# Layer 1 as split float32r matmuls in batch-major form with a turn stage, streamed W_top1 pieces, ScalarE-built one-hot chunks, and a new split of fill emptying between engines

A Trainium2 kernel in raw Bass, reviewed for correctness before it was run.

## The reference

~~~python
import numpy as np
import jax
import jax.numpy as jnp
def _softmax(x, axis=-1):
    return jax.nn.softmax(x, axis=axis)
def _gelu(x):
    return jax.nn.gelu(x, approximate=True)
def _silu(x):
    return jax.nn.silu(x)
def _sigmoid(x):
    return jax.nn.sigmoid(x)
def _layernorm(x, axis=-1, eps=1e-05):
    m = jnp.mean(x, axis=axis, keepdims=True)
    v = jnp.var(x, axis=axis, keepdims=True)
    return (x - m) / jnp.sqrt(v + eps)
def _scatter_add(tgt, idx, src, axis=0):
    return tgt.at[idx].add(src)
def _segment_sum(src, seg, n):
    return jax.ops.segment_sum(src, seg, n)
kernel_name = 'mk_dlrm_tower_d1_rec_r8_40e70d'
def setup_inputs(seed: int=0):
    np.random.seed(seed)
    _w = jnp.asarray
    def _rec_inputs():
        import jax
        import jax.numpy as jnp
        _tk = jax.random.key(seed)
        ids = jnp.stack([jax.random.randint(jax.random.fold_in(_tk, 200 + f), (512,), 0, v, jnp.int32) for f, v in enumerate([1000, 125000, 12500, 1250, 1000, 1000, 1250, 1000, 12500, 1250, 12500, 12500, 1250, 1250, 1250, 1000, 1000, 1000, 12500, 12500, 12500, 1000, 1000, 1000, 1000, 1000])], axis=1)
        tbl_0 = 0.05 * jax.random.normal(jax.random.fold_in(_tk, 500 + 0), (1000, 128), jnp.float32)
        tbl_1 = 0.05 * jax.random.normal(jax.random.fold_in(_tk, 500 + 1), (125000, 128), jnp.float32)
        tbl_2 = 0.05 * jax.random.normal(jax.random.fold_in(_tk, 500 + 2), (12500, 128), jnp.float32)
        tbl_3 = 0.05 * jax.random.normal(jax.random.fold_in(_tk, 500 + 3), (1250, 128), jnp.float32)
        tbl_4 = 0.05 * jax.random.normal(jax.random.fold_in(_tk, 500 + 4), (1000, 128), jnp.float32)
        tbl_5 = 0.05 * jax.random.normal(jax.random.fold_in(_tk, 500 + 5), (1000, 128), jnp.float32)
        tbl_6 = 0.05 * jax.random.normal(jax.random.fold_in(_tk, 500 + 6), (1250, 128), jnp.float32)
        tbl_7 = 0.05 * jax.random.normal(jax.random.fold_in(_tk, 500 + 7), (1000, 128), jnp.float32)
        tbl_8 = 0.05 * jax.random.normal(jax.random.fold_in(_tk, 500 + 8), (12500, 128), jnp.float32)
        tbl_9 = 0.05 * jax.random.normal(jax.random.fold_in(_tk, 500 + 9), (1250, 128), jnp.float32)
        tbl_10 = 0.05 * jax.random.normal(jax.random.fold_in(_tk, 500 + 10), (12500, 128), jnp.float32)
        tbl_11 = 0.05 * jax.random.normal(jax.random.fold_in(_tk, 500 + 11), (12500, 128), jnp.float32)
        tbl_12 = 0.05 * jax.random.normal(jax.random.fold_in(_tk, 500 + 12), (1250, 128), jnp.float32)
        tbl_13 = 0.05 * jax.random.normal(jax.random.fold_in(_tk, 500 + 13), (1250, 128), jnp.float32)
        tbl_14 = 0.05 * jax.random.normal(jax.random.fold_in(_tk, 500 + 14), (1250, 128), jnp.float32)
        tbl_15 = 0.05 * jax.random.normal(jax.random.fold_in(_tk, 500 + 15), (1000, 128), jnp.float32)
        tbl_16 = 0.05 * jax.random.normal(jax.random.fold_in(_tk, 500 + 16), (1000, 128), jnp.float32)
        tbl_17 = 0.05 * jax.random.normal(jax.random.fold_in(_tk, 500 + 17), (1000, 128), jnp.float32)
        tbl_18 = 0.05 * jax.random.normal(jax.random.fold_in(_tk, 500 + 18), (12500, 128), jnp.float32)
        tbl_19 = 0.05 * jax.random.normal(jax.random.fold_in(_tk, 500 + 19), (12500, 128), jnp.float32)
        tbl_20 = 0.05 * jax.random.normal(jax.random.fold_in(_tk, 500 + 20), (12500, 128), jnp.float32)
        tbl_21 = 0.05 * jax.random.normal(jax.random.fold_in(_tk, 500 + 21), (1000, 128), jnp.float32)
        tbl_22 = 0.05 * jax.random.normal(jax.random.fold_in(_tk, 500 + 22), (1000, 128), jnp.float32)
        tbl_23 = 0.05 * jax.random.normal(jax.random.fold_in(_tk, 500 + 23), (1000, 128), jnp.float32)
        tbl_24 = 0.05 * jax.random.normal(jax.random.fold_in(_tk, 500 + 24), (1000, 128), jnp.float32)
        tbl_25 = 0.05 * jax.random.normal(jax.random.fold_in(_tk, 500 + 25), (1000, 128), jnp.float32)
        _rk = jax.random.fold_in(_tk, 7)
        r_bottom_output = -0.000520686 + 1.00062 * jax.random.normal(jax.random.fold_in(_rk, 101), (512, 128), jnp.float32)
        W_top1 = 0.0456912 * jax.random.normal(jax.random.fold_in(_tk, 801), (479, 512), jnp.float32)
        W_top2 = 0.0441942 * jax.random.normal(jax.random.fold_in(_tk, 802), (512, 256), jnp.float32)
        W_top3 = 0.0625 * jax.random.normal(jax.random.fold_in(_tk, 803), (256, 1), jnp.float32)
        b_top1 = jnp.zeros((512,), jnp.float32)
        b_top2 = jnp.zeros((256,), jnp.float32)
        return (r_bottom_output, ids, tbl_0, tbl_1, tbl_2, tbl_3, tbl_4, tbl_5, tbl_6, tbl_7, tbl_8, tbl_9, tbl_10, tbl_11, tbl_12, tbl_13, tbl_14, tbl_15, tbl_16, tbl_17, tbl_18, tbl_19, tbl_20, tbl_21, tbl_22, tbl_23, tbl_24, tbl_25, W_top1, b_top1, W_top2, b_top2, W_top3)
    r_bottom_output, ids, tbl_0, tbl_1, tbl_2, tbl_3, tbl_4, tbl_5, tbl_6, tbl_7, tbl_8, tbl_9, tbl_10, tbl_11, tbl_12, tbl_13, tbl_14, tbl_15, tbl_16, tbl_17, tbl_18, tbl_19, tbl_20, tbl_21, tbl_22, tbl_23, tbl_24, tbl_25, W_top1, b_top1, W_top2, b_top2, W_top3 = _rec_inputs()
    def _L0_rec_setup():
        import jax, jax.numpy as jnp
        import numpy as np
        NUM_FEATURES = 27
        _TRIU_I, _TRIU_J = np.triu_indices(NUM_FEATURES, k=1)
        key = jax.random.key(seed)
        k1, k2 = jax.random.split(key)
        bottom_output = jax.random.normal(k1, (2048, 128), dtype=jnp.float32)
        embeddings = jax.random.normal(k2, (2048, 26, 128), dtype=jnp.float32)
        return {'bottom_output': bottom_output, 'embeddings': embeddings}
    _L0_rec_all = _L0_rec_setup()
    _L0_rec_in = {k: v for k, v in _L0_rec_all.items() if k in ()}
    del _L0_rec_all
    return {'r_bottom_output': r_bottom_output, 'ids': ids, 'tbl_0': tbl_0, 'tbl_1': tbl_1, 'tbl_2': tbl_2, 'tbl_3': tbl_3, 'tbl_4': tbl_4, 'tbl_5': tbl_5, 'tbl_6': tbl_6, 'tbl_7': tbl_7, 'tbl_8': tbl_8, 'tbl_9': tbl_9, 'tbl_10': tbl_10, 'tbl_11': tbl_11, 'tbl_12': tbl_12, 'tbl_13': tbl_13, 'tbl_14': tbl_14, 'tbl_15': tbl_15, 'tbl_16': tbl_16, 'tbl_17': tbl_17, 'tbl_18': tbl_18, 'tbl_19': tbl_19, 'tbl_20': tbl_20, 'tbl_21': tbl_21, 'tbl_22': tbl_22, 'tbl_23': tbl_23, 'tbl_24': tbl_24, 'tbl_25': tbl_25, 'W_top1': W_top1, 'b_top1': b_top1, 'W_top2': W_top2, 'b_top2': b_top2, 'W_top3': W_top3}
def reference(r_bottom_output, ids, tbl_0, tbl_1, tbl_2, tbl_3, tbl_4, tbl_5, tbl_6, tbl_7, tbl_8, tbl_9, tbl_10, tbl_11, tbl_12, tbl_13, tbl_14, tbl_15, tbl_16, tbl_17, tbl_18, tbl_19, tbl_20, tbl_21, tbl_22, tbl_23, tbl_24, tbl_25, W_top1, b_top1, W_top2, b_top2, W_top3):
    import jax
    import jax.numpy as jnp
    def _L0_rec_ref(bottom_output, embeddings):
        import jax, jax.numpy as jnp
        import numpy as np
        NUM_FEATURES = 27
        _TRIU_I, _TRIU_J = np.triu_indices(NUM_FEATURES, k=1)
        all_emb = jnp.concatenate([bottom_output[:, None, :], embeddings], axis=1)
        gram = jnp.einsum('bfd,bgd->bfg', all_emb, all_emb)
        return gram[:, _TRIU_I, _TRIU_J]
    e = jnp.stack([tbl_0[ids[:, 0]], tbl_1[ids[:, 1]], tbl_2[ids[:, 2]], tbl_3[ids[:, 3]], tbl_4[ids[:, 4]], tbl_5[ids[:, 5]], tbl_6[ids[:, 6]], tbl_7[ids[:, 7]], tbl_8[ids[:, 8]], tbl_9[ids[:, 9]], tbl_10[ids[:, 10]], tbl_11[ids[:, 11]], tbl_12[ids[:, 12]], tbl_13[ids[:, 13]], tbl_14[ids[:, 14]], tbl_15[ids[:, 15]], tbl_16[ids[:, 16]], tbl_17[ids[:, 17]], tbl_18[ids[:, 18]], tbl_19[ids[:, 19]], tbl_20[ids[:, 20]], tbl_21[ids[:, 21]], tbl_22[ids[:, 22]], tbl_23[ids[:, 23]], tbl_24[ids[:, 24]], tbl_25[ids[:, 25]]], axis=1)
    z = _L0_rec_ref(r_bottom_output, e)
    z = z.reshape(z.shape[0], -1)
    h = jnp.concatenate([z, r_bottom_output], axis=1)
    h = jnp.maximum(h @ W_top1 + b_top1, 0.0)
    h = jnp.maximum(h @ W_top2 + b_top2, 0.0)
    y = h @ W_top3
    return y
_drawn_inputs = setup_inputs
def setup_inputs(seed=0):
    import zlib
    import numpy as np
    out = dict(_drawn_inputs(seed))
    spreads = {'b_top1': (0.0, 0.1), 'b_top2': (0.0, 0.1)}
    factors = {}
    for name, (base, spread) in spreads.items():
        noise = np.random.default_rng([zlib.crc32(name.encode()), seed]).standard_normal(out[name].shape)
        drawn = base * np.exp(spread * noise) if base else spread * noise
        out[name] = jnp.asarray(drawn.astype(out[name].dtype))
    for name, factor in factors.items():
        out[name] = (out[name] * factor).astype(out[name].dtype)
    return out
~~~

## The kernel before

This version passed the check below.

~~~python
from contextlib import ExitStack
import concourse.bass as bass
from concourse import mybir
F32 = mybir.dt.float32
F32R = mybir.dt.float32r
I32 = mybir.dt.int32
ALU = mybir.AluOpType
ACT = mybir.ActivationFunctionType
P = 128
BATCH = 512
TILES = BATCH // P
D = 128
TABLE_ROWS = [1000, 125000, 12500, 1250, 1000, 1000, 1250, 1000, 12500, 1250, 12500, 12500, 1250,
              1250, 1250, 1000, 1000, 1000, 12500, 12500, 12500, 1000, 1000, 1000, 1000, 1000]
TABLES = len(TABLE_ROWS)
FEATURES = TABLES + 1
HIDDEN1, HIDDEN2 = 512, 256
ROWS, CHUNKS = 1000, 8
SPREAD = ROWS // CHUNKS
ONE_HOT = [f for f in range(TABLES) if TABLE_ROWS[f] == ROWS][:8]
GATHERED = [f for f in range(TABLES) if f not in ONE_HOT]
POSITIONS = [0] + [f + 1 for f in ONE_HOT] + [f + 1 for f in GATHERED]
FIRST_GATHERED = 1 + len(ONE_HOT)
PER_FILL = 4
GROUPS = [range(i, min(i + PER_FILL, len(GATHERED))) for i in range(0, len(GATHERED), PER_FILL)]
CLASSES = 4
CLASS = P // CLASSES
Z_CHUNKS = -(-FEATURES // CLASSES)
FILL_BANKS = 3
HALF = P // 2
def order_of_work():
    items = [("bottom",), ("one_hot", 0), ("one_hot", 1)]
    items_of_tile = lambda t: [("group", t, k) for k in range(len(GROUPS))]
    waiting = [("one_hot", n) for n in range(2, len(ONE_HOT))]
    for t in range(TILES):
        if t > 0:
            waiting += [("gram", t - 1), ("layer1", t - 1), ("layer2", t - 1), ("layer3", t - 1)]
        for item in items_of_tile(t):
            items.append(item)
            if waiting:
                items.append(waiting.pop(0))
    t = TILES - 1
    return items + waiting + [("gram", t), ("layer1", t), ("layer2", t), ("layer3", t)]
WORK = order_of_work()
FILLS = [w for w in WORK if w[0] in ("bottom", "one_hot", "group")]
def fills_of(engine, before):
    return (before + 1 - engine) // 2
def looked_up(n):
    return FILLS.index(("one_hot", n)) + 1
def build(nc, bottom, ids, ids_by_table, tables, w1_pairs, w1, w2, b2, w3, out):
    with ExitStack() as ctx:
        def sb(name, shape, dt=F32):
            return ctx.enter_context(nc.sbuf_tensor(name, shape, dt))
        def ps(name, shape):
            return ctx.enter_context(nc.psum_tensor(name, shape, F32))
        def sem(name):
            return ctx.enter_context(nc.semaphore(name))
        ids_sb = sb("ids_sb", [P, TILES, TABLES], I32)
        bottom_sb = sb("bottom_sb", [P, TILES, D])
        rows_sb = sb("rows_sb", [P, TILES, len(GATHERED), D])
        feat = sb("feat", [P, BATCH, FEATURES])
        z = sb("z", [P, 2, Z_CHUNKS, P])
        w1p_sb = sb("w1p_sb", [P, Z_CHUNKS, HIDDEN1])
        w1b_sb = sb("w1b_sb", [P, HIDDEN1])
        w2_sb = sb("w2_sb", [P, HIDDEN1 // P, HIDDEN2])
        w3_sb = sb("w3_sb", [P, HIDDEN2 // P])
        b2_sb = sb("b2_sb", [P, HIDDEN2 // P])
        h1 = sb("h1", [P, HIDDEN1 // P, P])
        h2 = sb("h2", [P, HIDDEN2 // P, P])
        y_sb = sb("y_sb", [P, TILES])
        identity = sb("identity", [P, P])
        row_number_i = sb("row_number_i", [P, CHUNKS], I32)
        row_number = sb("row_number", [P, CHUNKS])
        ids_bc = sb("ids_bc", [P, len(ONE_HOT), BATCH], I32)
        table_sb = sb("table_sb", [P, 2, CHUNKS, D])
        table_hi = sb("table_hi", [P, 2, CHUNKS, D], F32R)
        table_lo = sb("table_lo", [P, 2, CHUNKS, D], F32R)
        one_hot = sb("one_hot", [P, 2, CHUNKS, BATCH], F32R)
        fill_ps = [ps(f"fill_ps{i}", [P, BATCH]) for i in range(FILL_BANKS)]
        gram_ps = ps("gram_ps", [P, CLASS, CLASS])
        h1_ps = ps("h1_ps", [P, HIDDEN1 // P, P])
        h2_bank = [ps("h2_ps0", [P, BATCH]), ps("h2_ps1", [P, BATCH])]
        h2_ps = [bank[:, 0:P] for bank in h2_bank]
        y_ps = h2_bank[0][:, P:P + TILES]
        ids_loaded = sem("ids_loaded")
        bottom_loaded = sem("bottom_loaded")
        ids_bc_loaded = sem("ids_bc_loaded")
        table_loaded = [sem(f"table_loaded{i}") for i in range(2)]
        weights_loaded = sem("weights_loaded")
        gathered = [[sem(f"gathered{t}_{k}") for k in range(len(GROUPS))] for t in range(TILES)]
        cleared = sem("cleared")
        identity_ready = sem("identity_ready")
        iota_ready = sem("iota_ready")
        row_number_ready = sem("row_number_ready")
        hi_ready = sem("hi_ready")
        lo_ready = sem("lo_ready")
        one_hot_ready = sem("one_hot_ready")
        z_preset = sem("z_preset")
        filled = sem("filled")
        emptied = [sem("emptied_by_vector"), sem("emptied_by_scalar")]
        gram_done = sem("gram_done")
        z_ready = [sem("z_ready_vector"), sem("z_ready_scalar")]
        layer1_done = sem("layer1_done")
        h1_ready = [sem("h1_ready_vector"), sem("h1_ready_scalar")]
        layer2_done = sem("layer2_done")
        h2_ready = [sem("h2_ready_vector"), sem("h2_ready_scalar")]
        layer3_done = sem("layer3_done")
        y_ready = sem("y_ready")
        stored = sem("stored")
        block = ctx.enter_context(nc.Block())
        @block.sync
        def _(sp):
            sp.dma_start(ids_sb[:], ids.rearrange("(p t) f -> p t f", t=TILES)).then_inc(ids_loaded, 16)
            def load_table(n):
                src = tables[ONE_HOT[n]].rearrange("(p c) d -> p c d", c=CHUNKS)
                most = SPREAD // 16 * 16
                sp.dma_start(table_sb[0:most, n % 2], src[0:most]).then_inc(table_loaded[n % 2], 16)
                sp.dma_start(table_sb[most:SPREAD, n % 2], src[most:SPREAD]).then_inc(table_loaded[n % 2], 16)
            for n, f in enumerate(ONE_HOT):
                sp.dma_start(ids_bc[:, n], ids_by_table[f:f + 1, :].to_broadcast([P, BATCH])).then_inc(ids_bc_loaded, 16)
                if n < 2:
                    load_table(n)
            sp.dma_start(bottom_sb[:], bottom.rearrange("(p t) d -> p t d", t=TILES)).then_inc(bottom_loaded, 16)
            for n in range(2, len(ONE_HOT)):
                sp.wait_ge(lo_ready, n - 1)
                load_table(n)
            sp.dma_start(w1p_sb[:], w1_pairs).then_inc(weights_loaded, 16)
            sp.dma_start(w1b_sb[:], w1[w1.shape[0] - D:, :]).then_inc(weights_loaded, 16)
            sp.dma_start(w2_sb[:], w2.rearrange("(c p) m -> p c m", p=P)).then_inc(weights_loaded, 16)
            sp.dma_start(w3_sb[:], w3.rearrange("(p c) o -> p (c o)", p=P)).then_inc(weights_loaded, 16)
            sp.dma_start(b2_sb[:], b2.rearrange("(p c) -> p c", p=P)).then_inc(weights_loaded, 16)
            sp.wait_ge(y_ready, 1)
            sp.dma_start(out.rearrange("(p t) o -> p (t o)", t=TILES), y_sb[:]).then_inc(stored, 16)
            sp.wait_ge(stored, 16)
        @block.gpsimd
        def _(pool):
            pool.memset(identity[:], 0.0).then_inc(cleared, 1)
            pool.iota(row_number_i[:], pattern=[[1, CHUNKS]], base=0, channel_multiplier=CHUNKS).then_inc(iota_ready, 1)
            pool.wait_ge(cleared, 1)
            pool.affine_select(out=identity[:], in_=identity[:], compare_op=ALU.not_equal, fill=1.0, base=0,
                               pattern=[[-1, P]], channel_multiplier=1).then_inc(identity_ready, 1)
            pool.wait_ge(ids_loaded, 16)
            for t in range(TILES):
                for k, group in enumerate(GROUPS):
                    for i in group:
                        f = GATHERED[i]
                        pool.indirect_dma_start(
                            rows_sb[:, t, i, :], None, tables[f],
                            bass.IndirectOffsetOnAxis(ap=ids_sb[:, t, f:f + 1], axis=0),
                        ).then_inc(gathered[t][k], 16)
        def copy_on(engine):
            return nc.vector.tensor_copy if engine == 0 else nc.scalar.copy
        def empty_fill(eng, engine, n):
            bank = fill_ps[n % FILL_BANKS]
            eng.wait_ge(filled, n + 1)
            item = FILLS[n]
            if item[0] == "bottom":
                src = bank[:].rearrange("d (t p) -> d p t", t=TILES)
                dst = feat[:, :, 0].rearrange("d (p t) -> d p t", t=TILES)
            elif item[0] == "one_hot":
                src, dst = bank[:], feat[:, :, 1 + item[1]]
            else:
                _, t, k = item
                count, first = len(GROUPS[k]), FIRST_GATHERED + GROUPS[k][0]
                src = bank[:, 0:count * P].rearrange("d (i p) -> d p i", i=count)
                dst = feat[:, t::TILES, first:first + count]
            copy_on(engine)(dst, src).then_inc(emptied[engine], 1)
        def empty_gram(eng, engine, t):
            eng.wait_ge(gram_done, t + 1)
            if t >= 2:
                eng.wait_ge(layer1_done, t - 1)
            for j in range(CLASSES):
                if j // 2 != engine:
                    continue
                for c in range(CLASSES):
                    chunks = len(range(c, FEATURES, CLASSES))
                    src = gram_ps[CLASS * j:CLASS * j + FEATURES, :, c:FEATURES:CLASSES]
                    dst = z[CLASS * c:CLASS * c + FEATURES, t % 2, 0:chunks, CLASS * j:CLASS * (j + 1)]
                    last = copy_on(engine)(dst, src.rearrange("f s g -> f g s"))
            last.then_inc(z_ready[engine], 1)
        @block.vector
        def _(dve):
            nc.vector.memset(z[:], 1.0).then_inc(z_preset, 1)
            dve.wait_ge(iota_ready, 1)
            nc.vector.tensor_copy(row_number[:], row_number_i[:]).then_inc(row_number_ready, 1)
            dve.wait_ge(row_number_ready, 1)
            def make_one_hot(n):
                dve.wait_ge(ids_bc_loaded, 16 * len(ONE_HOT))
                if n >= 2:
                    dve.wait_ge(filled, looked_up(n - 2))
                for c in range(CHUNKS):
                    last = nc.vector.tensor_scalar(one_hot[0:SPREAD, n % 2, c], ids_bc[0:SPREAD, n],
                                                   row_number[0:SPREAD, c:c + 1], None, ALU.is_equal)
                last.then_inc(one_hot_ready, 1)
                dve.wait_ge(hi_ready, n + 1)
                nc.vector.tensor_tensor(table_lo[0:SPREAD, n % 2], table_sb[0:SPREAD, n % 2],
                                        table_hi[0:SPREAD, n % 2].bitcast(F32), ALU.subtract).then_inc(lo_ready, 1)
            make_one_hot(0)
            make_one_hot(1)
            for item in WORK:
                if item in FILLS:
                    n = FILLS.index(item)
                    if n % 2 == 0:
                        empty_fill(dve, 0, n)
                    if item[0] == "one_hot" and item[1] + 2 < len(ONE_HOT):
                        make_one_hot(item[1] + 2)
                elif item[0] == "gram":
                    if item[1] == 0:
                        dve.wait_ge(z_preset, 1)
                    empty_gram(dve, 0, item[1])
                elif item[0] == "layer1":
                    dve.wait_ge(layer1_done, item[1] + 1)
                    nc.vector.tensor_scalar_max(h1[0:HALF], h1_ps[0:HALF], 0.0).then_inc(h1_ready[0], 1)
                elif item[0] == "layer2":
                    dve.wait_ge(layer2_done, item[1] + 1)
                    nc.vector.tensor_scalar(h2[:, 0], h2_ps[0], b2_sb[:, 0:1], 0.0, ALU.add, ALU.max).then_inc(h2_ready[0], 1)
            dve.wait_ge(layer3_done, 1)
            nc.vector.tensor_copy(y_sb[:], y_ps).then_inc(y_ready, 1)
        @block.scalar
        def _(act):
            def split_table(n):
                act.wait_ge(table_loaded[n % 2], 32 * (n // 2 + 1))
                if n >= 2:
                    act.wait_ge(filled, looked_up(n - 2))
                nc.scalar.copy(table_hi[0:SPREAD, n % 2], table_sb[0:SPREAD, n % 2]).then_inc(hi_ready, 1)
            split_table(0)
            split_table(1)
            for item in WORK:
                if item in FILLS:
                    n = FILLS.index(item)
                    if n % 2 == 1:
                        empty_fill(act, 1, n)
                    if item[0] == "one_hot" and item[1] + 2 < len(ONE_HOT):
                        split_table(item[1] + 2)
                elif item[0] == "gram":
                    if item[1] == 0:
                        act.wait_ge(z_preset, 1)
                    empty_gram(act, 1, item[1])
                elif item[0] == "layer1":
                    act.wait_ge(layer1_done, item[1] + 1)
                    nc.scalar.activation(h1[HALF:P], h1_ps[HALF:P], ACT.Relu).then_inc(h1_ready[1], 1)
                elif item[0] == "layer2":
                    act.wait_ge(layer2_done, item[1] + 1)
                    nc.scalar.activation(h2[:, 1], h2_ps[1], ACT.Relu, bias=b2_sb[:, 1:2]).then_inc(h2_ready[1], 1)
        @block.tensor
        def _(pe):
            def bank_free(n):
                m = n - FILL_BANKS
                if m >= 0:
                    pe.wait_ge(emptied[m % 2], fills_of(m % 2, m + 1))
            def all_emptied(n):
                for engine in (0, 1):
                    pe.wait_ge(emptied[engine], fills_of(engine, n))
            def fill(n):
                item = FILLS[n]
                bank = fill_ps[n % FILL_BANKS]
                bank_free(n)
                if item[0] == "bottom":
                    pe.wait_ge(identity_ready, 1)
                    pe.wait_ge(bottom_loaded, 16)
                    for t in range(TILES):
                        last = nc.tensor.transpose(bank[:, t * P:(t + 1) * P], bottom_sb[:, t], identity[:])
                    last.then_inc(filled, 1)
                elif item[0] == "group":
                    _, t, k = item
                    pe.wait_ge(gathered[t][k], 16 * len(GROUPS[k]))
                    for at, i in enumerate(GROUPS[k]):
                        last = nc.tensor.transpose(bank[:, at * P:(at + 1) * P], rows_sb[:, t, i], identity[:])
                    last.then_inc(filled, 1)
                else:
                    m = item[1]
                    pe.wait_ge(one_hot_ready, m + 1)
                    pe.wait_ge(lo_ready, m + 1)
                    for c in range(CHUNKS):
                        for part in (table_hi, table_lo):
                            last = nc.tensor.matmul(bank[:], part[0:SPREAD, m % 2, c], one_hot[0:SPREAD, m % 2, c],
                                                    start=(c == 0 and part is table_hi),
                                                    stop=(c == CHUNKS - 1 and part is table_lo))
                    last.then_inc(filled, 1)
            def gram(t, fills_before):
                all_emptied(fills_before)
                if t >= 1:
                    for engine in (0, 1):
                        pe.wait_ge(z_ready[engine], t)
                for s in range(CLASS):
                    for j in range(CLASSES):
                        e = feat[:, TILES * (CLASS * j + s) + t, :]
                        last = nc.tensor.matmul(gram_ps[CLASS * j:CLASS * j + FEATURES, s, 0:FEATURES], e, e,
                                                start=True, stop=True)
                last.then_inc(gram_done, 1)
            def layer1(t):
                if t == 0:
                    pe.wait_ge(weights_loaded, 16 * 5)
                for engine in (0, 1):
                    pe.wait_ge(z_ready[engine], t + 1)
                for nb in range(HIDDEN1 // P):
                    cols = slice(nb * P, (nb + 1) * P)
                    nc.tensor.matmul(h1_ps[:, nb], w1b_sb[:, cols], feat[:, t::TILES, 0], start=True, stop=False)
                    for g in range(Z_CHUNKS):
                        last = nc.tensor.matmul(h1_ps[:, nb], w1p_sb[:, g, cols], z[:, t % 2, g],
                                                start=False, stop=(g == Z_CHUNKS - 1))
                last.then_inc(layer1_done, 1)
            def layer2(t):
                for engine in (0, 1):
                    pe.wait_ge(h1_ready[engine], t + 1)
                for mb in range(HIDDEN2 // P):
                    for nb in range(HIDDEN1 // P):
                        last = nc.tensor.matmul(h2_ps[mb], w2_sb[:, nb, mb::HIDDEN2 // P], h1[:, nb],
                                                start=(nb == 0), stop=(nb == HIDDEN1 // P - 1))
                last.then_inc(layer2_done, 1)
            def layer3(t):
                for engine in (0, 1):
                    pe.wait_ge(h2_ready[engine], t + 1)
                for mb in range(HIDDEN2 // P):
                    last = nc.tensor.matmul(y_ps[:, t:t + 1], h2[:, mb], w3_sb[:, mb:mb + 1],
                                            start=(mb == 0), stop=(mb == HIDDEN2 // P - 1))
                if t == TILES - 1:
                    last.then_inc(layer3_done, 1)
            fills = 0
            for item in WORK:
                if item in FILLS:
                    fill(fills)
                    fills += 1
                elif item[0] == "gram":
                    gram(item[1], fills)
                elif item[0] == "layer1":
                    layer1(item[1])
                elif item[0] == "layer2":
                    layer2(item[1])
                else:
                    layer3(item[1])
def kernel(**inputs):
    import numpy as np
    import concourse.bacc as bacc
    from concourse.bass_utils import run_bass_kernel_spmd
    nc = bacc.Bacc("TRN2", target_bir_lowering=False, num_devices=1)
    arrays = {}
    def give(name, a):
        a = np.ascontiguousarray(a)
        arrays[name] = a
        return nc.dram_tensor(name, a.shape, mybir.dt.from_np(a.dtype), kind="ExternalInput").ap()
    w1 = np.asarray(inputs["W_top1"])
    pair = np.zeros((FEATURES, FEATURES), np.int64)
    pair[np.triu_indices(FEATURES, k=1)] = np.arange(FEATURES * (FEATURES - 1) // 2)
    pairs = np.zeros((P, Z_CHUNKS, HIDDEN1), w1.dtype)
    for j in range(FEATURES):
        for i in range(j):
            lo, hi = sorted((POSITIONS[i], POSITIONS[j]))
            pairs[CLASS * (j % CLASSES) + i, j // CLASSES] = w1[pair[lo, hi]]
    pairs[FEATURES, 0] = np.asarray(inputs["b_top1"])
    ids = np.asarray(inputs["ids"])
    out = nc.dram_tensor("y", (BATCH, 1), F32, kind="ExternalOutput").ap()
    build(nc, give("bottom", inputs["r_bottom_output"]), give("ids", ids), give("ids_by_table", ids.T),
          [give(f"tbl_{f}", inputs[f"tbl_{f}"]) for f in range(TABLES)], give("w1_pairs", pairs), give("w1", w1),
          give("w2", inputs["W_top2"]), give("b2", inputs["b_top2"]), give("w3", inputs["W_top3"]), out)
    return run_bass_kernel_spmd(nc, [arrays], core_ids=[0]).results[0]["y"]
~~~

## The change

The change moves layer 1 from fp32 matmuls to three float32r products (hi·hi, hi·lo, lo·hi) with the batch on the output partitions, then transposes h1 through a new "turn" fill. W_top1 is packed on the host into eight chunks, streamed in pieces of two and split into hi and lo parts on chip. ScalarE builds two of the eight one-hot chunks as relu(1 − |id − row|). It also empties every early fill bank, so that VectorE is free for one-hot and splitting work, and buffers such as `rows_sb`, `ids_bc` and `z` are shrunk to make room.

~~~diff
--- before.py
+++ after.py
@@ -26,29 +26,35 @@
 CLASSES = 4
 CLASS = P // CLASSES
 Z_CHUNKS = -(-FEATURES // CLASSES)
 FILL_BANKS = 3
+W1_CHUNKS = Z_CHUNKS + 1
+W1_PIECE = 2
+W1_PIECES = W1_CHUNKS // W1_PIECE
+BY_SCALAR = (3, 7)
 HALF = P // 2
 def order_of_work():
     items = [("bottom",), ("one_hot", 0), ("one_hot", 1)]
-    items_of_tile = lambda t: [("group", t, k) for k in range(len(GROUPS))]
     waiting = [("one_hot", n) for n in range(2, len(ONE_HOT))]
     for t in range(TILES):
         if t > 0:
-            waiting += [("gram", t - 1), ("layer1", t - 1), ("layer2", t - 1), ("layer3", t - 1)]
-        for item in items_of_tile(t):
-            items.append(item)
-            if waiting:
-                items.append(waiting.pop(0))
-    t = TILES - 1
-    return items + waiting + [("gram", t), ("layer1", t), ("layer2", t), ("layer3", t)]
+            waiting += [(stage, t - 1) for stage in STAGES]
+        for k in range(len(GROUPS)):
+            items.append(("group", t, k))
+            items += waiting[:PACE[t]]
+            waiting = waiting[PACE[t]:]
+    return items + waiting + [(stage, TILES - 1) for stage in STAGES]
+STAGES = ("gram", "layer1", "turn", "layer2", "layer3")
+PACE = [1, 2, 2, 2]
 WORK = order_of_work()
-FILLS = [w for w in WORK if w[0] in ("bottom", "one_hot", "group")]
+FILLS = [w for w in WORK if w[0] in ("bottom", "one_hot", "group", "turn")]
+def emptied_by(n):
+    return 1 if n < FILLS.index(("one_hot", len(ONE_HOT) - 1)) else n % 2
 def fills_of(engine, before):
-    return (before + 1 - engine) // 2
+    return sum(emptied_by(n) == engine for n in range(before))
 def looked_up(n):
     return FILLS.index(("one_hot", n)) + 1
-def build(nc, bottom, ids, ids_by_table, tables, w1_pairs, w1, w2, b2, w3, out):
+def build(nc, bottom, ids, ids_by_table, tables, w1, w2, b2, w3, out):
     with ExitStack() as ctx:
         def sb(name, shape, dt=F32):
             return ctx.enter_context(nc.sbuf_tensor(name, shape, dt))
         def ps(name, shape):
@@ -56,51 +62,70 @@
         def sem(name):
             return ctx.enter_context(nc.semaphore(name))
         ids_sb = sb("ids_sb", [P, TILES, TABLES], I32)
         bottom_sb = sb("bottom_sb", [P, TILES, D])
-        rows_sb = sb("rows_sb", [P, TILES, len(GATHERED), D])
+        rows_sb = sb("rows_sb", [P, 2, len(GATHERED), D])
         feat = sb("feat", [P, BATCH, FEATURES])
-        z = sb("z", [P, 2, Z_CHUNKS, P])
-        w1p_sb = sb("w1p_sb", [P, Z_CHUNKS, HIDDEN1])
-        w1b_sb = sb("w1b_sb", [P, HIDDEN1])
+        z = sb("z", [P, Z_CHUNKS, P])
+        z_hi = sb("z_hi", [P, Z_CHUNKS, P], F32R)
+        z_lo = sb("z_lo", [P, Z_CHUNKS, P], F32R)
+        bottom_hi = sb("bottom_hi", [P, BATCH], F32R)
+        bottom_lo = sb("bottom_lo", [P, BATCH], F32R)
+        w1_sb = sb("w1_sb", [P, 2, W1_PIECE, HIDDEN1])
+        w1_hi = sb("w1_hi", [P, W1_CHUNKS, HIDDEN1], F32R)
+        w1_lo = sb("w1_lo", [P, W1_CHUNKS, HIDDEN1], F32R)
         w2_sb = sb("w2_sb", [P, HIDDEN1 // P, HIDDEN2])
         w3_sb = sb("w3_sb", [P, HIDDEN2 // P])
         b2_sb = sb("b2_sb", [P, HIDDEN2 // P])
-        h1 = sb("h1", [P, HIDDEN1 // P, P])
+        h1 = sb("h1", [P, HIDDEN1])
+        h1_turned = sb("h1_turned", [P, HIDDEN1 // P, P])
         h2 = sb("h2", [P, HIDDEN2 // P, P])
         y_sb = sb("y_sb", [P, TILES])
         identity = sb("identity", [P, P])
         row_number_i = sb("row_number_i", [P, CHUNKS], I32)
         row_number = sb("row_number", [P, CHUNKS])
-        ids_bc = sb("ids_bc", [P, len(ONE_HOT), BATCH], I32)
+        minus_row = sb("minus_row", [P, CHUNKS])
+        one = sb("one", [P, 1])
+        distance = sb("distance", [P, BATCH])
+        ids_bc = sb("ids_bc", [P, 2, BATCH], I32)
         table_sb = sb("table_sb", [P, 2, CHUNKS, D])
         table_hi = sb("table_hi", [P, 2, CHUNKS, D], F32R)
         table_lo = sb("table_lo", [P, 2, CHUNKS, D], F32R)
         one_hot = sb("one_hot", [P, 2, CHUNKS, BATCH], F32R)
         fill_ps = [ps(f"fill_ps{i}", [P, BATCH]) for i in range(FILL_BANKS)]
         gram_ps = ps("gram_ps", [P, CLASS, CLASS])
-        h1_ps = ps("h1_ps", [P, HIDDEN1 // P, P])
+        h1_ps = ps("h1_ps", [P, HIDDEN1])
         h2_bank = [ps("h2_ps0", [P, BATCH]), ps("h2_ps1", [P, BATCH])]
         h2_ps = [bank[:, 0:P] for bank in h2_bank]
         y_ps = h2_bank[0][:, P:P + TILES]
         ids_loaded = sem("ids_loaded")
         bottom_loaded = sem("bottom_loaded")
-        ids_bc_loaded = sem("ids_bc_loaded")
         table_loaded = [sem(f"table_loaded{i}") for i in range(2)]
         weights_loaded = sem("weights_loaded")
+        w1_loaded = [sem(f"w1_loaded{i}") for i in range(2)]
+        w1_hi_ready = sem("w1_hi_ready")
+        w1_lo_ready = sem("w1_lo_ready")
+        bottom_hi_ready = sem("bottom_hi_ready")
+        bottom_lo_ready = sem("bottom_lo_ready")
         gathered = [[sem(f"gathered{t}_{k}") for k in range(len(GROUPS))] for t in range(TILES)]
         cleared = sem("cleared")
         identity_ready = sem("identity_ready")
         iota_ready = sem("iota_ready")
+        one_ready = sem("one_ready")
         row_number_ready = sem("row_number_ready")
+        minus_row_ready = sem("minus_row_ready")
         hi_ready = sem("hi_ready")
         lo_ready = sem("lo_ready")
         one_hot_ready = sem("one_hot_ready")
+        one_hot_chunk_ready = sem("one_hot_chunk_ready")
+        distance_ready = sem("distance_ready")
         z_preset = sem("z_preset")
         filled = sem("filled")
         emptied = [sem("emptied_by_vector"), sem("emptied_by_scalar")]
         gram_done = sem("gram_done")
         z_ready = [sem("z_ready_vector"), sem("z_ready_scalar")]
+        z_hi_ready = sem("z_hi_ready")
+        z_lo_ready = sem("z_lo_ready")
         layer1_done = sem("layer1_done")
         h1_ready = [sem("h1_ready_vector"), sem("h1_ready_scalar")]
         layer2_done = sem("layer2_done")
         h2_ready = [sem("h2_ready_vector"), sem("h2_ready_scalar")]
@@ -111,22 +136,28 @@
         @block.sync
         def _(sp):
             sp.dma_start(ids_sb[:], ids.rearrange("(p t) f -> p t f", t=TILES)).then_inc(ids_loaded, 16)
             def load_table(n):
-                src = tables[ONE_HOT[n]].rearrange("(p c) d -> p c d", c=CHUNKS)
+                f = ONE_HOT[n]
+                sp.dma_start(ids_bc[:, n % 2], ids_by_table[f:f + 1, :].to_broadcast([P, BATCH])).then_inc(table_loaded[n % 2], 16)
+                src = tables[f].rearrange("(p c) d -> p c d", c=CHUNKS)
                 most = SPREAD // 16 * 16
                 sp.dma_start(table_sb[0:most, n % 2], src[0:most]).then_inc(table_loaded[n % 2], 16)
                 sp.dma_start(table_sb[most:SPREAD, n % 2], src[most:SPREAD]).then_inc(table_loaded[n % 2], 16)
-            for n, f in enumerate(ONE_HOT):
-                sp.dma_start(ids_bc[:, n], ids_by_table[f:f + 1, :].to_broadcast([P, BATCH])).then_inc(ids_bc_loaded, 16)
-                if n < 2:
-                    load_table(n)
+            def load_w1(i):
+                sp.dma_start(w1_sb[:, i % 2], w1[:, i * W1_PIECE:(i + 1) * W1_PIECE]).then_inc(w1_loaded[i % 2], 16)
+            load_table(0)
             sp.dma_start(bottom_sb[:], bottom.rearrange("(p t) d -> p t d", t=TILES)).then_inc(bottom_loaded, 16)
+            load_table(1)
+            load_w1(0)
+            load_w1(1)
             for n in range(2, len(ONE_HOT)):
                 sp.wait_ge(lo_ready, n - 1)
+                sp.wait_ge(one_hot_chunk_ready, len(BY_SCALAR) * (n - 1))
                 load_table(n)
-            sp.dma_start(w1p_sb[:], w1_pairs).then_inc(weights_loaded, 16)
-            sp.dma_start(w1b_sb[:], w1[w1.shape[0] - D:, :]).then_inc(weights_loaded, 16)
+            for i in range(2, W1_PIECES):
+                sp.wait_ge(w1_lo_ready, i - 1)
+                load_w1(i)
             sp.dma_start(w2_sb[:], w2.rearrange("(c p) m -> p c m", p=P)).then_inc(weights_loaded, 16)
             sp.dma_start(w3_sb[:], w3.rearrange("(p c) o -> p (c o)", p=P)).then_inc(weights_loaded, 16)
             sp.dma_start(b2_sb[:], b2.rearrange("(p c) -> p c", p=P)).then_inc(weights_loaded, 16)
             sp.wait_ge(y_ready, 1)
@@ -138,15 +169,18 @@
             pool.iota(row_number_i[:], pattern=[[1, CHUNKS]], base=0, channel_multiplier=CHUNKS).then_inc(iota_ready, 1)
             pool.wait_ge(cleared, 1)
             pool.affine_select(out=identity[:], in_=identity[:], compare_op=ALU.not_equal, fill=1.0, base=0,
                                pattern=[[-1, P]], channel_multiplier=1).then_inc(identity_ready, 1)
+            pool.memset(one[:], 1.0).then_inc(one_ready, 1)
             pool.wait_ge(ids_loaded, 16)
             for t in range(TILES):
                 for k, group in enumerate(GROUPS):
+                    if t >= 2:
+                        pool.wait_ge(filled, FILLS.index(("group", t - 2, k)) + 1)
                     for i in group:
                         f = GATHERED[i]
                         pool.indirect_dma_start(
-                            rows_sb[:, t, i, :], None, tables[f],
+                            rows_sb[:, t % 2, i, :], None, tables[f],
                             bass.IndirectOffsetOnAxis(ap=ids_sb[:, t, f:f + 1], axis=0),
                         ).then_inc(gathered[t][k], 16)
         def copy_on(engine):
             return nc.vector.tensor_copy if engine == 0 else nc.scalar.copy
@@ -156,59 +190,80 @@
             item = FILLS[n]
             if item[0] == "bottom":
                 src = bank[:].rearrange("d (t p) -> d p t", t=TILES)
                 dst = feat[:, :, 0].rearrange("d (p t) -> d p t", t=TILES)
+                nc.scalar.copy(bottom_hi[:], bank[:]).then_inc(bottom_hi_ready, 1)
             elif item[0] == "one_hot":
                 src, dst = bank[:], feat[:, :, 1 + item[1]]
+            elif item[0] == "turn":
+                src, dst = bank[:], h1_turned[:].rearrange("n b p -> n (b p)")
             else:
                 _, t, k = item
                 count, first = len(GROUPS[k]), FIRST_GATHERED + GROUPS[k][0]
                 src = bank[:, 0:count * P].rearrange("d (i p) -> d p i", i=count)
                 dst = feat[:, t::TILES, first:first + count]
             copy_on(engine)(dst, src).then_inc(emptied[engine], 1)
         def empty_gram(eng, engine, t):
             eng.wait_ge(gram_done, t + 1)
-            if t >= 2:
-                eng.wait_ge(layer1_done, t - 1)
+            if t >= 1:
+                eng.wait_ge(z_hi_ready, t)
+                eng.wait_ge(z_lo_ready, t)
             for j in range(CLASSES):
                 if j // 2 != engine:
                     continue
                 for c in range(CLASSES):
                     chunks = len(range(c, FEATURES, CLASSES))
                     src = gram_ps[CLASS * j:CLASS * j + FEATURES, :, c:FEATURES:CLASSES]
-                    dst = z[CLASS * c:CLASS * c + FEATURES, t % 2, 0:chunks, CLASS * j:CLASS * (j + 1)]
+                    dst = z[CLASS * c:CLASS * c + FEATURES, 0:chunks, CLASS * j:CLASS * (j + 1)]
                     last = copy_on(engine)(dst, src.rearrange("f s g -> f g s"))
             last.then_inc(z_ready[engine], 1)
         @block.vector
         def _(dve):
             nc.vector.memset(z[:], 1.0).then_inc(z_preset, 1)
             dve.wait_ge(iota_ready, 1)
             nc.vector.tensor_copy(row_number[:], row_number_i[:]).then_inc(row_number_ready, 1)
             dve.wait_ge(row_number_ready, 1)
+            nc.vector.tensor_scalar(minus_row[:], row_number[:], -1.0, None, ALU.mult).then_inc(minus_row_ready, 1)
             def make_one_hot(n):
-                dve.wait_ge(ids_bc_loaded, 16 * len(ONE_HOT))
+                dve.wait_ge(table_loaded[n % 2], 48 * (n // 2 + 1))
                 if n >= 2:
                     dve.wait_ge(filled, looked_up(n - 2))
-                for c in range(CHUNKS):
-                    last = nc.vector.tensor_scalar(one_hot[0:SPREAD, n % 2, c], ids_bc[0:SPREAD, n],
+                for c in (c for c in range(CHUNKS) if c not in BY_SCALAR):
+                    last = nc.vector.tensor_scalar(one_hot[0:SPREAD, n % 2, c], ids_bc[0:SPREAD, n % 2],
                                                    row_number[0:SPREAD, c:c + 1], None, ALU.is_equal)
                 last.then_inc(one_hot_ready, 1)
                 dve.wait_ge(hi_ready, n + 1)
                 nc.vector.tensor_tensor(table_lo[0:SPREAD, n % 2], table_sb[0:SPREAD, n % 2],
                                         table_hi[0:SPREAD, n % 2].bitcast(F32), ALU.subtract).then_inc(lo_ready, 1)
+            def split_w1(i):
+                dve.wait_ge(w1_hi_ready, i + 1)
+                nc.vector.tensor_tensor(w1_lo[:, i * W1_PIECE:(i + 1) * W1_PIECE], w1_sb[:, i % 2],
+                                        w1_hi[:, i * W1_PIECE:(i + 1) * W1_PIECE].bitcast(F32),
+                                        ALU.subtract).then_inc(w1_lo_ready, 1)
             make_one_hot(0)
             make_one_hot(1)
             for item in WORK:
                 if item in FILLS:
                     n = FILLS.index(item)
-                    if n % 2 == 0:
+                    if emptied_by(n) == 0:
                         empty_fill(dve, 0, n)
+                    if item[0] == "bottom":
+                        dve.wait_ge(emptied[1], 1)
+                        nc.vector.tensor_tensor(bottom_lo[:].rearrange("d (t p) -> d t p", t=TILES),
+                                                feat[:, :, 0].rearrange("d (p t) -> d t p", t=TILES),
+                                                bottom_hi[:].bitcast(F32).rearrange("d (t p) -> d t p", t=TILES),
+                                                ALU.subtract).then_inc(bottom_lo_ready, 1)
                     if item[0] == "one_hot" and item[1] + 2 < len(ONE_HOT):
                         make_one_hot(item[1] + 2)
+                    if item == ("one_hot", len(ONE_HOT) - 2):
+                        for i in range(W1_PIECES):
+                            split_w1(i)
                 elif item[0] == "gram":
                     if item[1] == 0:
                         dve.wait_ge(z_preset, 1)
                     empty_gram(dve, 0, item[1])
+                    dve.wait_ge(z_hi_ready, item[1] + 1)
+                    nc.vector.tensor_tensor(z_lo[:], z[:], z_hi[:].bitcast(F32), ALU.subtract).then_inc(z_lo_ready, 1)
                 elif item[0] == "layer1":
                     dve.wait_ge(layer1_done, item[1] + 1)
                     nc.vector.tensor_scalar_max(h1[0:HALF], h1_ps[0:HALF], 0.0).then_inc(h1_ready[0], 1)
                 elif item[0] == "layer2":
@@ -218,25 +273,47 @@
             nc.vector.tensor_copy(y_sb[:], y_ps).then_inc(y_ready, 1)
         @block.scalar
         def _(act):
             def split_table(n):
-                act.wait_ge(table_loaded[n % 2], 32 * (n // 2 + 1))
+                act.wait_ge(table_loaded[n % 2], 48 * (n // 2 + 1))
                 if n >= 2:
                     act.wait_ge(filled, looked_up(n - 2))
                 nc.scalar.copy(table_hi[0:SPREAD, n % 2], table_sb[0:SPREAD, n % 2]).then_inc(hi_ready, 1)
+                for at, c in enumerate(BY_SCALAR):
+                    done = n * len(BY_SCALAR) + at
+                    if done:
+                        act.wait_ge(one_hot_chunk_ready, done)
+                    nc.scalar.activation(distance[0:SPREAD], ids_bc[0:SPREAD, n % 2], ACT.Abs,
+                                         bias=minus_row[0:SPREAD, c:c + 1]).then_inc(distance_ready, 1)
+                    act.wait_ge(distance_ready, done + 1)
+                    nc.scalar.activation(one_hot[0:SPREAD, n % 2, c], distance[0:SPREAD], ACT.Relu,
+                                         bias=one[0:SPREAD], scale=-1.0).then_inc(one_hot_chunk_ready, 1)
+            def split_w1(i):
+                act.wait_ge(w1_loaded[i % 2], 16 * (i // 2 + 1))
+                nc.scalar.copy(w1_hi[:, i * W1_PIECE:(i + 1) * W1_PIECE], w1_sb[:, i % 2]).then_inc(w1_hi_ready, 1)
+            act.wait_ge(minus_row_ready, 1)
+            act.wait_ge(one_ready, 1)
             split_table(0)
             split_table(1)
             for item in WORK:
                 if item in FILLS:
                     n = FILLS.index(item)
-                    if n % 2 == 1:
+                    if emptied_by(n) == 1:
                         empty_fill(act, 1, n)
                     if item[0] == "one_hot" and item[1] + 2 < len(ONE_HOT):
                         split_table(item[1] + 2)
+                    if item == ("one_hot", len(ONE_HOT) - 2):
+                        for i in range(W1_PIECES):
+                            split_w1(i)
                 elif item[0] == "gram":
                     if item[1] == 0:
                         act.wait_ge(z_preset, 1)
                     empty_gram(act, 1, item[1])
+                    act.wait_ge(z_ready[0], item[1] + 1)
+                    act.wait_ge(z_ready[1], item[1] + 1)
+                    if item[1] >= 1:
+                        act.wait_ge(layer1_done, item[1])
+                    nc.scalar.copy(z_hi[:], z[:]).then_inc(z_hi_ready, 1)
                 elif item[0] == "layer1":
                     act.wait_ge(layer1_done, item[1] + 1)
                     nc.scalar.activation(h1[HALF:P], h1_ps[HALF:P], ACT.Relu).then_inc(h1_ready[1], 1)
                 elif item[0] == "layer2":
@@ -264,13 +341,20 @@
                 elif item[0] == "group":
                     _, t, k = item
                     pe.wait_ge(gathered[t][k], 16 * len(GROUPS[k]))
                     for at, i in enumerate(GROUPS[k]):
-                        last = nc.tensor.transpose(bank[:, at * P:(at + 1) * P], rows_sb[:, t, i], identity[:])
+                        last = nc.tensor.transpose(bank[:, at * P:(at + 1) * P], rows_sb[:, t % 2, i], identity[:])
+                    last.then_inc(filled, 1)
+                elif item[0] == "turn":
+                    for engine in (0, 1):
+                        pe.wait_ge(h1_ready[engine], item[1] + 1)
+                    for nb in range(HIDDEN1 // P):
+                        last = nc.tensor.transpose(bank[:, nb * P:(nb + 1) * P], h1[:, nb * P:(nb + 1) * P], identity[:])
                     last.then_inc(filled, 1)
                 else:
                     m = item[1]
                     pe.wait_ge(one_hot_ready, m + 1)
+                    pe.wait_ge(one_hot_chunk_ready, len(BY_SCALAR) * (m + 1))
                     pe.wait_ge(lo_ready, m + 1)
                     for c in range(CHUNKS):
                         for part in (table_hi, table_lo):
                             last = nc.tensor.matmul(bank[:], part[0:SPREAD, m % 2, c], one_hot[0:SPREAD, m % 2, c],
@@ -289,24 +373,29 @@
                                                 start=True, stop=True)
                 last.then_inc(gram_done, 1)
             def layer1(t):
                 if t == 0:
-                    pe.wait_ge(weights_loaded, 16 * 5)
-                for engine in (0, 1):
-                    pe.wait_ge(z_ready[engine], t + 1)
-                for nb in range(HIDDEN1 // P):
-                    cols = slice(nb * P, (nb + 1) * P)
-                    nc.tensor.matmul(h1_ps[:, nb], w1b_sb[:, cols], feat[:, t::TILES, 0], start=True, stop=False)
-                    for g in range(Z_CHUNKS):
-                        last = nc.tensor.matmul(h1_ps[:, nb], w1p_sb[:, g, cols], z[:, t % 2, g],
-                                                start=False, stop=(g == Z_CHUNKS - 1))
+                    pe.wait_ge(bottom_lo_ready, 1)
+                    pe.wait_ge(w1_lo_ready, W1_PIECES)
+                bottom_part = slice(t * P, (t + 1) * P)
+                for x, w in ((bottom_hi, w1_hi), (bottom_hi, w1_lo), (bottom_lo, w1_hi)):
+                    nc.tensor.matmul(h1_ps[:], x[:, bottom_part], w[:, Z_CHUNKS],
+                                     start=(x is bottom_hi and w is w1_hi), stop=False)
+                pe.wait_ge(z_hi_ready, t + 1)
+                for g in range(Z_CHUNKS):
+                    nc.tensor.matmul(h1_ps[:], z_hi[:, g], w1_hi[:, g], start=False, stop=False)
+                    nc.tensor.matmul(h1_ps[:], z_hi[:, g], w1_lo[:, g], start=False, stop=False)
+                pe.wait_ge(z_lo_ready, t + 1)
+                for g in range(Z_CHUNKS):
+                    last = nc.tensor.matmul(h1_ps[:], z_lo[:, g], w1_hi[:, g], start=False, stop=(g == Z_CHUNKS - 1))
                 last.then_inc(layer1_done, 1)
-            def layer2(t):
-                for engine in (0, 1):
-                    pe.wait_ge(h1_ready[engine], t + 1)
+            def layer2(t, fills_before):
+                if t == 0:
+                    pe.wait_ge(weights_loaded, 16 * 3)
+                all_emptied(fills_before)
                 for mb in range(HIDDEN2 // P):
                     for nb in range(HIDDEN1 // P):
-                        last = nc.tensor.matmul(h2_ps[mb], w2_sb[:, nb, mb::HIDDEN2 // P], h1[:, nb],
+                        last = nc.tensor.matmul(h2_ps[mb], w2_sb[:, nb, mb::HIDDEN2 // P], h1_turned[:, nb],
                                                 start=(nb == 0), stop=(nb == HIDDEN1 // P - 1))
                 last.then_inc(layer2_done, 1)
             def layer3(t):
                 for engine in (0, 1):
@@ -325,9 +414,9 @@
                     gram(item[1], fills)
                 elif item[0] == "layer1":
                     layer1(item[1])
                 elif item[0] == "layer2":
-                    layer2(item[1])
+                    layer2(item[1], fills)
                 else:
                     layer3(item[1])
 def kernel(**inputs):
     import numpy as np
@@ -341,16 +430,17 @@
         return nc.dram_tensor(name, a.shape, mybir.dt.from_np(a.dtype), kind="ExternalInput").ap()
     w1 = np.asarray(inputs["W_top1"])
     pair = np.zeros((FEATURES, FEATURES), np.int64)
     pair[np.triu_indices(FEATURES, k=1)] = np.arange(FEATURES * (FEATURES - 1) // 2)
-    pairs = np.zeros((P, Z_CHUNKS, HIDDEN1), w1.dtype)
+    pairs = np.zeros((P, W1_CHUNKS, HIDDEN1), w1.dtype)
     for j in range(FEATURES):
         for i in range(j):
             lo, hi = sorted((POSITIONS[i], POSITIONS[j]))
             pairs[CLASS * (j % CLASSES) + i, j // CLASSES] = w1[pair[lo, hi]]
     pairs[FEATURES, 0] = np.asarray(inputs["b_top1"])
+    pairs[:, Z_CHUNKS] = w1[w1.shape[0] - D:]
     ids = np.asarray(inputs["ids"])
     out = nc.dram_tensor("y", (BATCH, 1), F32, kind="ExternalOutput").ap()
     build(nc, give("bottom", inputs["r_bottom_output"]), give("ids", ids), give("ids_by_table", ids.T),
-          [give(f"tbl_{f}", inputs[f"tbl_{f}"]) for f in range(TABLES)], give("w1_pairs", pairs), give("w1", w1),
+          [give(f"tbl_{f}", inputs[f"tbl_{f}"]) for f in range(TABLES)], give("w1", pairs),
           give("w2", inputs["W_top2"]), give("b2", inputs["b_top2"]), give("w3", inputs["W_top3"]), out)
     return run_bass_kernel_spmd(nc, [arrays], core_ids=[0]).results[0]["y"]
~~~

## The check

The check is the build for the chip, then a run in the instruction-level simulator with its race detector on. The run must end, and the outputs must be finite and agree with the reference within bounds. The ways it can end:

A. it passes
B. a data race: two accesses to the same memory (SBUF, PSUM or DRAM) that nothing orders, a PSUM bank conflict among them
C. a semaphore race: a wait that different increments can meet, or an increment or clear that is not ordered with a wait and can change what the wait sees
D. deadlock or hang: instructions wait on each other for ever, whether the build finds the cycle, the simulator stops, or the run times out
E. NaN or inf turns up in an output or on the way
F. wrong values: finite, but they differ from the reference by more than the check allows
G. a read of memory that was never written or still holds another tile's data, or an access out of bounds
H. the build refuses the kernel: no space, an operand or instruction that the hardware rules do not allow, or a check of the builder such as low-precision accumulation
I. the chip stops the program with an error

## The review, before the run

**Fill banks (highest risk).** FILLS now runs: 0 bottom, 1 oh0, 2 oh1, 3 g00, 4 oh2, 5 g01, and so on to 12 oh6, 13 g10, 14 oh7, 15 g11, 16 turn0, up to 32 turn3. `emptied_by(n)` returns 1 for every n < 14 and n % 2 from there on. VectorE, ScalarE, `fills_of` and `all_emptied` follow this rule.

`bank_free` on the PE is unchanged: `pe.wait_ge(emptied[m % 2], fills_of(m % 2, m + 1))`. It still takes the emptier from parity.
- Odd m < 14: it waits for `emptied[1] >= m + 1`, which is correct.
- Even m < 14: it waits for `emptied[0] >= fills_of(0, m + 1)`, which is 0, so the wait is always met.
- m >= 14: parity and `emptied_by` agree.

Fill 3 (g00) reuses bank 0. ScalarE reads bank 0 twice for fill 0, first into `bottom_hi` and then into `feat`.

Other orderings that might cover fill 3:
- `gathered[0][0]` depends only on `ids_loaded`.
- The preceding PE work, fill 2, waits for `one_hot_ready` 2, `one_hot_chunk_ready` 4 and `lo_ready` 2.
- ScalarE reaches chunk count 4 at the end of `split_table(1)`, before its loop empties fill 0. VectorE's `lo_ready` 2 also precedes its loop.

Nothing orders the PE's transposes into bank 0 after ScalarE's reads.

The same hole exists for n = 5, 7, 9, 11 and 13. For n = 5, fill 4 waits for `emptied[1] >= 2` and chunk count 6. ScalarE satisfies both before it empties fill 2. Fill 15 is safe, because `gram(0)` runs first and `all_emptied(15)` requires `emptied[1] >= 14`. The PE may often be slow enough that values survive, but no semaphore supplies the order. The Trainium skill's "PSUM — Partial Sum Buffer" says a PE write meeting a ScalarE read in one bank and quadrant is a collision that hardware does not arbitrate.

**Checked and found safe**
- `table_loaded`: three DMAs of 16 per load, waits of 48·(n//2+1). Reload n waits for `lo_ready >= n-1` and `one_hot_chunk_ready >= 2(n-1)`, which covers both readers of `ids_bc` and `table_sb`.
- `distance`: each Abs waits for the previous Relu, and each Relu waits for its Abs.
- `one_hot` and `table_hi` reuse: both engines wait for `filled` at `looked_up(n-2)`.
- `w1_sb`: piece i reloads after `w1_lo_ready >= i-1`; four pieces, and layer 1 waits for 4.
- `rows_sb`: tile t ≥ 2 waits for the `filled` count of group (t-2, k).
- `z`: rewritten only after `z_hi_ready` and `z_lo_ready` reach t. `z_hi` waits for `layer1_done >= t`, and `z_lo` follows `z_hi`.
- `h1_ps`, `h1`, `h1_turned`: PE order places turn(t) and layer2(t) before layer1(t+1). layer2 waits for all fills emptied, and the turns (16, 22, 28, 32) are emptied by VectorE.
- `bottom_lo`: `emptied[1] >= 1` follows both ScalarE copies.
- `weights_loaded`: three DMAs, wait of 48.
- Deadlock: VectorE, ScalarE and the PE walk WORK in the same order, and the w1 hi/lo/load ring advances.
- Space: SBUF comes to about 205,400 bytes per partition, under 208 KiB. PSUM is 3+2+1+2 = 8 banks.
- Layout: column p of tile t is row 4p+t in `bottom_hi`, `z` and `feat`. Bias row 27 of chunk 0 meets the preset 1.0, and unused preset rows meet zero weights.
- Accumulation: one `start` per `h1_ps` group.
- Numerics: the one-hot from integer distances is exact, and only lo·lo is dropped.

**Least trusted place:** `bank_free`, whose idea of the emptier no longer matches `emptied_by`.

Chances: A 4%, B 88%, C 2%, D 1%, E 0.5%, F 2%, G 0.5%, H 1.5%, I 0.5%.

Forecast: B.

## The result

The version failed with a data race.

~~~text
PsumBankConflict: PSUM bank conflict (core 0): PE WRITE(fill_ps0) and the earlier Activation READ(fill_ps0) both use PSUM bank 0, partitions 0-31, and nothing orders them: the earlier instruction is Activation instruction #12 and engine PE is only synchronized with Activation instructions through #10. Two engines may not access one 2048-byte PSUM bank within the same 32-partition quadrant at the same time, reads included and whether or not their bytes overlap (here partitions 0-127 on Activation and 0-127 on PE): the bank is one single-ported RAM per partition and the hardware does not arbitrate. On trn2 the NEFF runs to completion and NRT reports TRAINIUM_NC_ERROR_TYPE_PSUM_COLLISION (NRT_EXEC_COMPLETED_WITH_ERR, code 1004), a colliding read can return corrupted data and a colliding Activation or DVE write is mostly dropped; measured for every pairing of a PE write, an Activation read or write and a DVE read or write in one block, clean across quadrants and across banks. Order the two with a semaphore wait, or put them on different banks. (neuron-cc's scheduler fences such pairs, in a pass concourse does not run; Tile serializes the accesses to each PSUM bank.)
Prior Instruction I-547 : ACT TensorCopy out=[dt.float32@feat_set:[[13824, 128], [27, 512]]] in=[dt.float32@fill_ps0_set:[[512, 128], [1, 128], [128, 4]]]  update:S[emptied_by_scalar]++1
Current Instruction I-788 :  PE Matmult wait:S[gathered0_0]>=64 out=[dt.float32@fill_ps0_set:[[512, 128], [1, 128]]] in=[dt.float32@identity_set:[[128, 128], [1, 128]], dt.float32@rows_sb_set:[[4608, 128], [1, 128]]] start_tensor_calc=True stop_tensor_calc=True is_transpose=True tile_size=(128, 128) tile_position=(0, 0) 
~~~

## The repair

A later version passed the same check. Against the failing version:

~~~diff
--- before.py
+++ after.py
@@ -324,7 +324,7 @@
             def bank_free(n):
                 m = n - FILL_BANKS
                 if m >= 0:
-                    pe.wait_ge(emptied[m % 2], fills_of(m % 2, m + 1))
+                    pe.wait_ge(emptied[emptied_by(m)], fills_of(emptied_by(m), m + 1))
             def all_emptied(n):
                 for engine in (0, 1):
                     pe.wait_ge(emptied[engine], fills_of(engine, n))
~~~

## Why

**The fault.** The change moves the job of emptying early fill banks to ScalarE. The new rule is `return 1 if n < FILLS.index(("one_hot", len(ONE_HOT) - 1)) else n % 2`. The index of one-hot 7 in FILLS is 14, so ScalarE empties fills 0 to 13 and parity holds from 14 on. `fills_of` and the walks of VectorE and ScalarE follow this rule. The PE's `bank_free` does not: it still has `pe.wait_ge(emptied[m % 2], fills_of(m % 2, m + 1))`.

Before the change the old `fills_of(0, 1)` was (1 + 1 − 0) // 2 = 1, so the PE waited for one emptying by VectorE, which did empty fill 0. After the change `fills_of(0, 1)` counts fills below 1 that VectorE empties. There are none, so the wait becomes `emptied[0] >= 0` and is always met.

**How the message comes about.** Fill 3 is `("group", 0, 0)`, with bank 3 % 3 = 0 and m = 0. Its only waits are that empty one and `gathered[0][0]` at 16 · 4 = 64, the wait printed on the Matmult. ScalarE's compute instructions count out as follows:
- `split_table(0)`: one copy, then Abs, Relu, Abs, Relu: #1 to #5.
- `split_table(1)`: #6 to #10.
- Fill 0: the copy into `bottom_hi` is #11 and the copy into `feat` is #12.

The last thing the PE learned of ScalarE was at fill 2, where it waited for `one_hot_chunk_ready` at 2 · 2 = 4. That is the Relu at #10. The message says exactly this: the read is #12 and the PE is synchronized only through #10. The read it prints, `[[512, 128], [1, 128], [128, 4]]`, is the rearranged source of the copy into `feat`.

By the same arithmetic fills 5, 7, 9, 11 and 13 (m = 2, 4, 6, 8, 10) have empty waits too. For each, the preceding one-hot fill waits only up to fill m − 1. Fill 15 (m = 12) also has an empty wait, but `gram(0)` runs before it and `all_emptied(15)` requires `emptied[1] >= 14`. The run shows only the first pair; the others come from the code.

**The repair.** One line changes: `pe.wait_ge(emptied[emptied_by(m)], fills_of(emptied_by(m), m + 1))`. For m = 0 this waits for `emptied[1] >= 1`, which the copy into `feat` raises. For every m below 14 it waits for m + 1 increments of `emptied[1]`. Only ScalarE raises that semaphore, once per fill that it empties and in fill order, so the count names the right emptying. From 14 on, `emptied_by(m)` equals m % 2 and nothing changes.

This is a cure. It adds the missing dependence between the PE's write and the read of the same bank, and the repaired version passed the same check. The repair touches nothing else, so the split layer 1, the turn stage, the streamed weights and the ScalarE one-hot chunks stayed as they were in the passing version.

**Not settled.** The report does not show whether the failing version would have given wrong values in the simulator, or how often the two accesses would overlap in time.

## On a chip

Yes, it could do harm: the PE may overwrite bank 0 before ScalarE has read the bottom features, and if the accesses overlap the Trainium skill's "PSUM — Partial Sum Buffer" says the run still completes, but with status 1004, and that colliding reads mostly return wrong data. Whether it happens in a given run depends on timing; no chip run is shown.

## The review in hindsight

The forecast was right, in letter and in cause. The deciding step evaluated the unchanged `bank_free` under the new rule: "Even m < 14: it waits for `emptied[0] >= fills_of(0, m + 1)`, which is 0, so the wait is always met."

It did not stop at the weak wait. It looked for another path that could order fill 3 after ScalarE's reads, and found that the PE's knowledge ended at chunk count 4, reached at the end of `split_table(1)`. The tool's "through #10" is that same point.

It also separated fill 15, which `all_emptied(15)` covers, from fills 5, 7, 9, 11 and 13, which nothing covers. No real flaw shows in the argument.

## What to carry to other kernels

When a change reassigns which engine does a step, search for every expression that still encodes the old assignment, including lines the diff leaves alone. Put real numbers into each wait: a threshold of 0 is no wait at all, and it neither hangs nor fails to build. Then ask what the waiting engine last learned of the new owner by any other semaphore, since an indirect path may cover some trips and not others.
